# A change to a kernel

A Trainium2 kernel in Tile. Each change is traced through the code before it is run; then its result is given, and at the end why.

## The inputs

From the reference program:

~~~python
kernel_name = 'mk_seq_postln_d1_jaxref_r8_d602ba'
_drawn_inputs = setup_inputs
def setup_inputs(seed: int=0):
    np.random.seed(seed)
    _w = jnp.asarray
    def _L0_attn_setup():
        import jax, jax.numpy as jnp
        import numpy as np
        DIM = 128
        N_HEADS = 16
        B, T = (2, 256)
        key = jax.random.key(seed)
        ks = jax.random.split(key, 9)
        s = 1.0 / np.sqrt(DIM)
        return {'x': jax.random.normal(ks[0], (B, T, DIM), dtype=jnp.float32), 'Wq': jax.random.normal(ks[1], (DIM, DIM), dtype=jnp.float32) * s, 'bq': jnp.zeros((DIM,), dtype=jnp.float32), 'Wk': jax.random.normal(ks[2], (DIM, DIM), dtype=jnp.float32) * s, 'bk': jnp.zeros((DIM,), dtype=jnp.float32), 'Wv': jax.random.normal(ks[3], (DIM, DIM), dtype=jnp.float32) * s, 'bv': jnp.zeros((DIM,), dtype=jnp.float32), 'Wo': jax.random.normal(ks[4], (DIM, DIM), dtype=jnp.float32) * s, 'bo': jnp.zeros((DIM,), dtype=jnp.float32)}
    _L0_attn_in = _L0_attn_setup()
    def _L0_ffn_setup():
        import jax, jax.numpy as jnp
        import numpy as np
        B, S, D, E, F = (2, 128, 128, 14, 256)
        key = jax.random.key(seed)
        k0, k1, k2, k3 = jax.random.split(key, 4)
        h = jax.random.normal(k0, (B, S, D), jnp.float32)
        gate_w = jax.random.normal(k1, (E, D), jnp.float32) * 0.02
        w1 = jax.random.normal(k2, (E, D, F), jnp.float32) * (1.0 / np.sqrt(D).astype(np.float32))
        b1 = jnp.zeros((E, F), jnp.float32)
        w2 = jax.random.normal(k3, (E, F, D), jnp.float32) * (1.0 / np.sqrt(F).astype(np.float32))
        b2 = jnp.zeros((E, D), jnp.float32)
        return {'h': h, 'gate_w': gate_w, 'w1': w1, 'b1': b1, 'w2': w2, 'b2': b2}
    _L0_ffn_in = _L0_ffn_setup()
    _d = {'L0_attn_x': _L0_attn_in['x'], 'L0_attn_Wq': _L0_attn_in['Wq'], 'L0_attn_bq': _L0_attn_in['bq'], 'L0_attn_Wk': _L0_attn_in['Wk'], 'L0_attn_bk': _L0_attn_in['bk'], 'L0_attn_Wv': _L0_attn_in['Wv'], 'L0_attn_bv': _L0_attn_in['bv'], 'L0_attn_Wo': _L0_attn_in['Wo'], 'L0_attn_bo': _L0_attn_in['bo'], 'L0_ffn_gate_w': _L0_ffn_in['gate_w'], 'L0_ffn_w1': _L0_ffn_in['w1'], 'L0_ffn_b1': _L0_ffn_in['b1'], 'L0_ffn_w2': _L0_ffn_in['w2'], 'L0_ffn_b2': _L0_ffn_in['b2']}
    _x0 = _d['L0_attn_x']
    _d['L0_attn_x'] = jax.random.normal(jax.random.fold_in(jax.random.key(seed), 1), (8, 512, 128), dtype=_x0.dtype)
    del _x0
    return _d
def setup_inputs(seed=0):
    import zlib
    import numpy as np
    out = dict(_drawn_inputs(seed))
    spreads = {'L0_attn_bq': (0.0, 0.63),
     'L0_attn_bk': (0.0, 0.8),
     'L0_attn_bv': (0.0, 0.1),
     'L0_attn_bo': (0.0, 0.1),
     'L0_ffn_b1': (0.0, 0.348),
     'L0_ffn_b2': (0.0, 0.1)}
    factors = {}
    for name, (base, spread) in spreads.items():
        noise = np.random.default_rng([zlib.crc32(name.encode()), seed]).standard_normal(out[name].shape)
        drawn = base * np.exp(spread * noise) if base else spread * noise
        out[name] = jnp.asarray(drawn.astype(out[name].dtype))
    for name, factor in factors.items():
        out[name] = (out[name] * factor).astype(out[name].dtype)
    return out
~~~

## The kernel

This version passes the check below. Parts that the changes do not touch are left out, as marked.

~~~python
from contextlib import ExitStack
import concourse.bass as bass
import concourse.tile as tile
from concourse import mybir
from concourse.masks import make_identity
from concourse._compat import with_exitstack
FP = mybir.dt.float32
AF = mybir.ActivationFunctionType
ALU = mybir.AluOpType
AX = mybir.AxisListType
BF = mybir.dt.bfloat16
I32 = mybir.dt.int32
P = 128
HEADS = 16
HD = 8
HS = 32
GH = P // HS
NG = HEADS // GH
PC = 3
KR = PC * PC * HD
KS = KR + PC
RING = 6
LAG = 12
LN_EPS = 1e-5
CLIP = 100.0
NEG = -1.0e30
LOWEST = -3.0e38
BIG = 1.0e6
ROUND = 12582912.0
SB = 2
# ... lines 31 to 49 left out
):
    nc = tc.nc
    B, T, D = x.shape
    E, _, F = w1.shape
    NQ = T // P
    NT = B * NQ
    NFC = F // P
    SCALE = 1.0 / float(D) ** 0.5
    N = B * T
    CAP = N + SB * P
    PW = D + 2
    WW = F + NFC * D + NFC
    BT = SB * P
    EARLY = -(-(2 * (B - 2) * T - E * (BT - 1)) // BT)
    TILES = (2 * N - EARLY * BT + E * (P - 1)) // P
    PAIRS = (TILES - E) // 2
    SINGLES = TILES - 2 * PAIRS
    BLOCKS = [(0, n, SB) for n in range(EARLY)]
# ... lines 68 to 70 left out
    NBLK = len(BLOCKS)
    NU = B * NG
    const = ctx.enter_context(tc.tile_pool(name="const", bufs=1))
    x_v = x.rearrange("b (t p) d -> p (b t) d", p=P)
    out_v = out.rearrange("b (t p) d -> p (b t) d", p=P)
    wnat = const.tile([P, 4, D], FP, tag="wnat", name="wnat")
    for i, w in enumerate((wq, wk, wv, wo)):
        nc.scalar.dma_start(wnat[:, i, :], w)
    x_sb = const.tile([P, NT, D], FP, tag="x_sb", name="x_sb")
    for b in range(B):
        nc.sync.dma_start(x_sb[:, b * NQ : (b + 1) * NQ, :], x_v[:, b * NQ : (b + 1) * NQ, :])
    ident = const.tile([P, P], FP, tag="ident", name="ident")
    make_identity(nc, ident)
    bias_q = const.tile([P, 1], FP, tag="bias_q", name="bias_q")
    bias_k = const.tile([P, 1], FP, tag="bias_k", name="bias_k")
# ... lines 86 to 90 left out
    bv_bc = const.tile([P, D], FP, tag="bv_bc", name="bv_bc")
    bo_bc = const.tile([P, D], FP, tag="bo_bc", name="bo_bc")
    nc.scalar.dma_start(bv_bc, bv.partition_broadcast(P))
    nc.scalar.dma_start(bo_bc, bo.partition_broadcast(P))
    gate_nat = const.tile([E, D], FP, tag="gate_nat", name="gate_nat")
    nc.scalar.dma_start(gate_nat, gate_w)
    b1_nat = const.tile([E * NFC, P], FP, tag="b1_nat", name="b1_nat")
    nc.scalar.dma_start(b1_nat, b1.rearrange("e (c f) -> (e c) f", f=P))
    b2_blk = const.tile([P, NQ, D], FP, tag="b2_blk", name="b2_blk")
# ... lines 100 to 102 left out
    causal_bf = const.tile([P, 2, P], BF, tag="causal_bf", name="causal_bf")
# ... lines 104 to 113 left out
    ident_bf = const.tile([P, P], BF, tag="ident_bf", name="ident_bf")
    make_identity(nc, ident_bf)
    rank = const.tile([P, E], FP, tag="rank", name="rank")
    for e in range(E):
        nc.gpsimd.memset(rank[:, e : e + 1], float(E - e))
    before_bf = const.tile([P, P], BF, tag="before_bf", name="before_bf")
# ... lines 120 to 129 left out
    ones_bf = const.tile([P, P], BF, tag="ones_bf", name="ones_bf")
    nc.gpsimd.memset(ones_bf, 1.0)
    ones = const.tile([P, P], FP, tag="ones", name="ones")
    nc.gpsimd.memset(ones, 1.0)
    power = const.tile([P, NQ], FP, tag="power", name="power")
    nc.gpsimd.memset(power, -0.5)
    def counting(name, shape, pattern, base, mult):
        raw = const.tile([P] + shape, I32, tag=f"{name}_i", name=f"{name}_i")
        nc.gpsimd.iota(raw, pattern=pattern, base=base, channel_multiplier=mult)
        dst = const.tile([P] + shape, FP, tag=name, name=name)
        nc.vector.tensor_copy(dst, raw)
        return dst
    row = counting("row", [1], [[0, 1]], 0, 1)
    base_e = counting("base_e", [E], [[CAP, E]], 0, 0)
    base_w = counting("base_w", [E], [[WW, E]], 0, 0)
    ids = counting("ids", [2, NT], [[N, 2], [P, NT]], 0, 1)
    place = const.tile([P, E], FP, tag="place", name="place")
    nc.vector.tensor_copy(place, base_e)
    wqT = const.tile([P, D], FP, tag="wqT", name="wqT")
    wkT = const.tile([P, D], FP, tag="wkT", name="wkT")
    DE = D + E
    wvX = const.tile([P, DE], FP, tag="wvX", name="wvX")
    woX = const.tile([P, DE], FP, tag="woX", name="woX")
    wvT, woT = wvX[:, 0:D], woX[:, 0:D]
    gate_sum = const.tile([P, E], FP, tag="gate_sum", name="gate_sum")
    gate_bias = const.tile([P, E], FP, tag="gate_bias", name="gate_bias")
    gateT = wvX[:, D:]
    b1T = const.tile([P, E * NFC], FP, tag="b1T", name="b1T")
    v_aug, qr, kr = [], [], []
    for i in range(2):
        va = const.tile([P, NQ, HEADS, HS], FP, tag=f"v_aug{i}", name=f"v_aug{i}")
# ... lines 161 to 163 left out
    minus = const.tile([PC, GH, T], BF, tag="minus", name="minus")
    nc.vector.memset(minus, -1.0)
    ring = const.tile([P, RING, 2, GH, T], BF, tag="ring", name="ring")
    for i in range(RING):
        at = (i - NU % RING) % RING
        qr.append(ring[0:KS, at, 0])
        kr.append(ring[0:KS, at, 1])
        nc.scalar.dma_start(kr[i][KR:KS], minus)
    WR = ring.rearrange("p i s j t -> p (i s j t)").bitcast(FP)
    y_sb = const.tile([P, NT, PW], FP, tag="y_sb", name="y_sb")
    nc.gpsimd.tensor_copy(y_sb[:, :, D + 1], ids[:, 0, :])
    stats = const.tile([P, NT, 2], FP, tag="stats", name="stats")
    w_all = const.tile([P, NT, HS], FP, tag="w_all", name="w_all")
    nc.gpsimd.memset(w_all, 0.0)
    def layernorm_stats(pool, src, t):
        st = pool.tile([P, nc.vector.BN_STATS_DIM], FP, tag="bn", name=f"bn_{t}", bufs=4)
        nc.vector.bn_stats(st, src)
        nc.vector.bn_aggr(stats[:, t, :], st)
    def layernorm_scale(pool, c, n):
        ts = slice(c * NQ, (c + 1) * NQ)
        rstd = pool.tile([P, NQ], FP, tag="rstd", name=f"rstd_{n}_{c}")
        shift = pool.tile([P, NQ], FP, tag="shift", name=f"shift_{n}_{c}")
        nc.gpsimd.tensor_scalar(rstd, stats[:, ts, 1], LN_EPS, 1.0, ALU.add, ALU.mult)
        nc.gpsimd.tensor_tensor(rstd, rstd, power, ALU.pow)
        nc.gpsimd.tensor_tensor(shift, stats[:, ts, 0], rstd, ALU.mult)
        nc.gpsimd.tensor_scalar(shift, shift, -1.0, 0.0, ALU.mult, ALU.add)
        return rstd, shift
    dram = ctx.enter_context(tc.tile_pool(name="dram", bufs=1, space=bass.MemoryType.DRAM))
    XS = dram.tile([E * CAP, PW], FP, tag="XS", name="XS")
    OS = dram.tile([2 * N, D], FP, tag="OS", name="OS")
    scatters = {}
    plan = ctx.enter_context(tc.tile_pool(name="plan", bufs=1))
    into = ctx.enter_context(tc.tile_pool(name="into", bufs=6))
    def scatter(key, dst, idx, src, bound):
        inst = nc.gpsimd.indirect_dma_start(
            dst,
            bass.IndirectOffsetOnAxis(ap=idx, axis=0),
            src,
            None,
            bounds_check=bound,
            oob_is_err=False,
        )
        tc.declare_no_dep(inst.ins, group=key, reason="no two of them write the same row")
        tc.add_to_no_dep_group(key, inst.ins)
        scatters.setdefault(key, []).append(inst.ins)
        return inst
    def after_scatters(inst, those):
        for s in those:
            tc.add_manual_dep(
                inst.ins,
                s.name,
                mybir.DependencyInfo(mybir.DependencyClass.Sync, mybir.DependencyReason.DATA),
                reason="reads what they wrote",
            )
    UN = 5
    BSTEP = NG * UN
    with tc.tile_pool(name="work", bufs=2) as work, tc.tile_pool(
        name="scratch", bufs=2, space=bass.MemoryType.DRAM
    ) as scratch, tc.tile_pool(
        name="ps_m", bufs=2, space=bass.MemoryType.PSUM
    ) as ps_m, ExitStack() as inner, tc.manual_schedule():
        probs = inner.enter_context(tc.tile_pool(name="probs", bufs=6))
        ps_u = inner.enter_context(
            tc.tile_pool(name="ps_u", bufs=3, space=bass.MemoryType.PSUM)
        )
        def bank(name, dt=FP):
            return ps_m.tile([P, 2048 // mybir.dt.size(dt)], dt, tag="bank", name=name)
        def unit(name):
            return ps_u.tile([P, 2, T], FP, tag="unit", name=name)
        wt = bank("wt")
        for i in range(4):
            nc.tensor.transpose(wt[:, i * P : (i + 1) * P], wnat[:, i, :], ident)
        for i, dst in enumerate((wqT, wkT)):
            nc.vector.tensor_copy(
                dst.rearrange("p (g d j) -> p g d j", j=GH, d=HD),
                wt[:, i * P : (i + 1) * P].rearrange("p (g j d) -> p g d j", j=GH, d=HD),
            )
        for i, dst in ((2, wvT), (3, woT)):
            nc.vector.tensor_copy(dst, wt[:, i * P : (i + 1) * P])
        gt = bank("gt")
        nc.tensor.transpose(gt[:, 0:E], gate_nat, ident[:E, :E])
        nc.vector.tensor_copy(gateT, gt[:, 0:E])
        bo_t = bank("bo_t")
        nc.tensor.transpose(bo_t[:, 0:P], bv_bc, ident)
        bvT = work.tile([P, T], FP, tag="num", name="bvT")[:, 0:P]
        nc.vector.tensor_copy(bvT, bo_t[:, 0:P])
        nc.tensor.matmul(bo_t[:, P : 2 * P], bvT, woT, start=True, stop=True)
        nc.vector.tensor_tensor(bo_bc, bo_bc, bo_t[:, P : 2 * P], ALU.add)
        nc.tensor.transpose(bo_t[:, 2 * P : 3 * P], bo_bc, ident)
        boT = work.tile([P, T], FP, tag="num", name="boT")[:, 0:P]
        nc.vector.tensor_copy(boT, bo_t[:, 2 * P : 3 * P])
        gp = bank("gp")
        for i, w in enumerate((wnat[:, 3, :], boT, ones)):
            nc.tensor.matmul(gp[:, i * P : i * P + E], w, gateT, start=True, stop=True)
        for i, dst in enumerate((woX[:, D:], gate_bias, gate_sum)):
            nc.vector.tensor_copy(dst, gp[:, i * P : i * P + E])
        bt = bank("bt")
        nc.tensor.transpose(bt[:, 0 : E * NFC], b1_nat, ident[: E * NFC, : E * NFC])
        nc.vector.tensor_copy(b1T, bt[:, 0 : E * NFC])
        jobs = {}
        def at(step, fn, *args):
            jobs.setdefault(step, []).append((fn, args))
        xTs, attns, pieces = {}, {}, {}
        def load_xT(b):
            tp = bank(f"xt_{b}")
            for t in range(NQ):
                nc.tensor.transpose(tp[:, t * P : (t + 1) * P], x_sb[:, b * NQ + t, :], ident)
            xTs[b] = work.tile([P, T], FP, tag="xT", name=f"xT_{b}")
            nc.scalar.copy(xTs[b], tp)
        xgs, lgs = {}, {}
        def wide_bank(name):
            ps = bank(name)
            return ps[:, 0 : 2 * DE].rearrange("p (t w) -> p t w", w=DE)
        def values(b):
            xgs[b] = work.tile([P, NQ, E], FP, tag="xg", name=f"xg_{b}", bufs=4)
            for half in range(2):
                vp = wide_bank(f"v_{b}_{half}")
                ts = slice(2 * half, 2 * half + 2)
                for t in range(2):
                    nc.tensor.matmul(
                        vp[:, t, :],
                        xTs[b][:, (2 * half + t) * P : (2 * half + t + 1) * P],
                        wvX,
                        start=True,
                        stop=True,
                    )
                nc.scalar.copy(
# ... lines 291 to 297 left out
        def split(step, b, w, bias, nm):
            ps = bank(f"{nm}_{b}")
            nc.tensor.matmul(ps, w, xTs[b], start=True, stop=True)
            pc = work.tile([P, PC, T], BF, tag=f"{nm}pc", name=f"{nm}pc_{b}", bufs=1)
            nc.scalar.activation(pc[:, 0, :], ps, AF.Identity, bias=bias)
            rest = work.tile([P, T], FP, tag=f"{nm}rest", name=f"{nm}rest_{b}", bufs=1)
# ... lines 304 to 306 left out
            sc = scratch.tile([NG * HD, PC, GH, T], BF, tag=f"{nm}sc", name=f"{nm}sc_{b}")
            pieces[nm, b] = sc
            def store(cs):
                for c in cs:
                    nc.sync.dma_start(sc[:, c].rearrange("d j t -> d j t"), pc[:, c, :])
            def others():
                nc.scalar.copy(pc[:, 1, :], rest)
                nc.vector.tensor_tensor(pc[:, 2, :], rest, pc[:, 1, :], ALU.subtract)
            if step < 0:
                others()
                store(range(PC))
            else:
                at(step + 1, others)
                at(step + 1, store, (0,))
                at(step + 2, store, (1, 2))
        def load_rows(u):
            b, g = divmod(u, NG)
            q, k = (
                pieces[nm, b][g * HD : (g + 1) * HD].rearrange("d c j t -> d c (j t)")
# ... lines 326 to 339 left out
        def scores(ps, col, u, j, qb, first):
            W = (qb + 1) * P
            nc.tensor.matmul(
                ps[:, col : col + W],
                qr[u % RING][0:KR, j, qb * P : (qb + 1) * P],
                kr[u % RING][0:KR, j, :W],
                start=first,
                stop=False,
                skip_group_check=True,
            )
        def mask(out, n):
            nc.tensor.matmul(
                out,
                ident_bf,
                causal_bf[:, 0:n, :],
                start=False,
                stop=True,
                skip_group_check=True,
            )
        def front(u, i):
            if i == 0:
                marks[u] = work.tile([P, GH, 8], FP, tag="mx", name=f"mx_{u}")
            mx = marks[u]
            ps = unit(f"f_{u}_{i}")
            for half in range(2):
                bk = ps[:, half, :]
                if i == 0:
                    for s in range(2):
                        scores(bk, s * 2 * P, u, 2 * half + s, 1, s == 0)
                    mask(bk.rearrange("p (s k) -> p s k", s=2)[:, :, P:], 2)
                elif i < 3:
                    j = 2 * (i - 1) + half
                    scores(bk, 0, u, j, 2, True)
                    scores(bk, 3 * P, u, j, 0, False)
                    mask(bk[:, 2 * P :].rearrange("p (s k) -> p s k", s=2), 2)
                else:
                    scores(bk, 0, u, 2 * (i - 3) + half, 3, True)
                    mask(bk[:, 3 * P :].unsqueeze(1), 1)
            if i == 0:
                nc.vector.reduce_max(
                    mx[:, :, 5], ps.rearrange("p b (s k) -> p (b s) k", s=2), axis=AX.X
                )
            elif i < 3:
                j = 2 * (i - 1)
                nc.vector.reduce_max(
                    mx[:, j : j + 2, 1:5],
                    ps.rearrange("p b (s k) -> p b s k", k=P),
                    axis=AX.X,
                )
            else:
                j = 2 * (i - 3)
                nc.vector.reduce_max(mx[:, j : j + 2, 7], ps, axis=AX.X)
            if i == 2:
                nc.vector.reduce_max(mx[:, :, 6], mx[:, :, 1:4], axis=AX.X)
        def shift_pieces(u):
            mx = marks.pop(u)[:, :, 4:8]
            mp = work.tile([P, PC, GH, NQ], BF, tag="mp", name=f"mp_{u}")
            rest = work.tile([P, GH, NQ], FP, tag="mrest", name=f"mrest_{u}")
            nc.gpsimd.tensor_copy(mp[:, 0], mx)
            nc.gpsimd.tensor_tensor(rest, mx, mp[:, 0], ALU.subtract)
            nc.gpsimd.tensor_copy(mp[:, 1], rest)
            nc.gpsimd.tensor_tensor(mp[:, 2], rest, mp[:, 1], ALU.subtract)
            marks[u] = mp
        def shift_rows(u):
            mp = marks.pop(u)
            n = PC * NQ * GH
            tp = bank(f"mt_{u}", BF)
            nc.tensor.transpose(tp[:n, :P], mp.rearrange("p c j q -> p (c j q)"), ident_bf)
            mt = work.tile([n, P], BF, tag="mt", name=f"mt_{u}")
            nc.scalar.copy(mt, tp[:n, :P])
            nc.sync.dma_start(
                qr[u % RING][KR:KS].rearrange("c j (q t) -> c (j q) t", t=P),
                mt,
            )
        avs, pts, outs, sums = {}, {}, {}, {}
        QUICK = B - 2
        PLAN = (12, 13, 14, 15, 16, 16, 20)
        def shifted(ps, col, u, j, kb, first):
            W = T - kb * P
            nc.tensor.matmul(
                ps[:, col : col + W],
                kr[u % RING][:, j, kb * P : (kb + 1) * P],
                qr[u % RING][:, j, kb * P :],
                start=first,
                stop=True,
                skip_group_check=True,
            )
        def select(pt, view, n):
            nc.gpsimd.affine_select(
                out=view,
                in_=view,
                pattern=[[0, k] for k in n] + [[1, P]],
                compare_op=ALU.is_ge,
                fill=0.0,
                base=0,
                channel_multiplier=-1,
            )
        def back(u, i):
            ps = unit(f"b_{u}_{i}")
            for half in range(2):
                bk = ps[:, half, :]
                if i < 2:
                    shifted(bk, 0, u, 2 * i + half, 0, True)
                elif i < 4:
                    j = 2 * (i - 2) + half
                    shifted(bk, 0, u, j, 1, True)
                    shifted(bk, 3 * P, u, j, 3, False)
                else:
                    for s in range(2):
                        shifted(bk, s * 2 * P, u, 2 * half + s, 2, s == 0)
            pt = probs.tile([P, 2, T], FP, tag="pt", name=f"pt_{u}_{i}")
            nc.scalar.activation(pt, ps, AF.Exp, scale=SCALE)
            if i < 2:
                select(pt, pt[:, :, 0:P], (2,))
            elif i < 4:
                for c in (0, 3):
                    select(pt, pt[:, :, c * P : (c + 1) * P], (2,))
            else:
                select(pt, pt.rearrange("p b (s k) -> p (b s) k", s=2)[:, :, 0:P], (4,))
            pts[u, i] = pt
        def product(u, kb):
            b, g = divmod(u, NG)
            if kb == 0:
                avs[u] = bank(f"av_{u}")
            W = T - kb * P
            for j in range(GH):
                if kb == 2:
                    p = pts[u, 4][:, j // 2, j % 2 * 2 * P :][:, :W]
                else:
                    first = 0 if kb == 0 else 2
                    p = pts[u, first + j // 2][:, j % 2, (3 * P if kb == 3 else 0) :][:, :W]
                nc.tensor.matmul(
                    avs[u][HS * j : HS * (j + 1), kb * P :],
                    v_aug[b % 2][:, kb, g * GH + j, :],
# ... lines 474 to 477 left out
        def evacuate(u):
            outs[u] = work.tile([P, T], FP, tag="oT", name=f"oT_{u}", bufs=3)
            nc.scalar.copy(outs[u], avs.pop(u))
            b, g = divmod(u, NG)
            if b < QUICK:
                if g == 0:
                    sums[b] = scratch.tile([NG, P, T], FP, tag="osc", name=f"osc_{b}")
                nc.sync.dma_start(sums[b][g], outs.pop(u))
        RW = HEADS * T // P
        def divisors(b):
            sc = sums[b].rearrange("g (j s) t -> (g j) s t", s=HS)
            den = work.tile([P, RW], FP, tag="den", name=f"den_{b}")
            for i in range(P // RW):
                rows = slice(i * HEADS // 2, (i + 1) * HEADS // 2)
                nc.sync.dma_start(
                    den[i * RW : (i + 1) * RW, :],
                    sc[rows, HD, :].rearrange("h (c t) -> h c t", t=RW),
                )
            num = work.tile([P, T], FP, tag="num", name=f"num_{b}")
            nc.sync.dma_start(num, sc[:, 0:HD, :])
            outs["n", b] = num, den
        def invert(b):
            num, den = outs["n", b]
            nc.vector.reciprocal(den, den)
            rd = scratch.tile([HEADS, T], FP, tag="rd", name=f"rd_{b}")
            nc.sync.dma_start(rd.rearrange("h (c t) -> (h c) t", t=RW), den)
            rec = work.tile([P, T], FP, tag="recT", name=f"recT_{b}", bufs=1)
            nc.sync.dma_start(rec, rd.unsqueeze(1).to_broadcast([HEADS, HD, T]))
            outs["n", b] = num, rec
        def multiply(b):
            num, rec = outs.pop(("n", b))
            eng = nc.gpsimd if b < B - 3 else nc.vector
            eng.tensor_tensor(num, num, rec, ALU.mult)
            outs["a", b] = num, outs.pop(("x", b))
        def divide(u):
            b, g = divmod(u, NG)
            oT = outs.pop(u)
            tr = bank(f"tr_{u}")
            for qb in range(NQ):
                nc.tensor.transpose(
                    tr[:, qb * P : (qb + 1) * P], oT[:, qb * P : (qb + 1) * P], ident
                )
            tr_v = tr.rearrange("p (q j s) -> p q j s", j=GH, s=HS)
            rec = work.tile([P, NQ, GH, 1], FP, tag="rec", name=f"rec_{u}")
            nc.vector.reciprocal(rec, tr_v[:, :, :, HD : HD + 1])
            if g == 0:
                attns[b] = work.tile(
                    [P, NQ, NG, GH, HD], FP, tag="attn", name=f"attn_{b}", bufs=1
                )
            nc.vector.tensor_tensor(
                attns[b][:, :, g],
                tr_v[:, :, :, 0:HD],
                rec.to_broadcast([P, NQ, GH, HD]),
                ALU.mult,
            )
        def project(b):
            attn = attns.pop(b)
            tp = bank(f"at_{b}")
            for qb in range(NQ):
                nc.tensor.transpose(
                    tp[:, qb * P : (qb + 1) * P],
                    attn[:, qb].rearrange("p g j d -> p (g j d)"),
                    ident,
                )
            aT = work.tile([P, T], FP, tag="aT", name=f"aT_{b}", bufs=1)
            nc.scalar.copy(aT, tp)
            outs["a", b] = aT, outs.pop(("x", b))
        def add_bias(b):
            xb = work.tile([P, NQ, D], FP, tag="xb", name=f"xb_{b}")
            nc.gpsimd.tensor_tensor(
                xb,
                x_sb[:, b * NQ : (b + 1) * NQ, :],
                bo_bc.unsqueeze(1).to_broadcast([P, NQ, D]),
                ALU.add,
            )
            outs["x", b] = xb
        def residual(b):
            aT, xb = outs.pop(("a", b))
            lgs[b] = work.tile([P, NQ, E], FP, tag="lg", name=f"lg_{b}")
            xg = xgs.pop(b)
            for half in range(2):
                op = wide_bank(f"op_{b}_{half}")
                ts = slice(2 * half, 2 * half + 2)
                for t in range(2):
                    nc.tensor.matmul(
                        op[:, t, :],
                        aT[:, (2 * half + t) * P : (2 * half + t + 1) * P],
                        woX,
                        start=True,
                        stop=True,
                    )
                nc.vector.tensor_tensor(
                    y_sb[:, b * NQ + 2 * half : b * NQ + 2 * half + 2, 0:D],
                    op[:, :, 0:D],
                    xb[:, ts, :],
                    ALU.add,
                )
                nc.vector.tensor_tensor(lgs[b][:, ts, :], op[:, :, D:], xg[:, ts, :], ALU.add)
        def statistics(b, blocks):
            for qb in blocks:
                layernorm_stats(work, y_sb[:, b * NQ + qb, 0:D], b * NQ + qb)
        def load_weights(e):
            at_e = WR[:, e * WW : (e + 1) * WW]
            nc.sync.dma_start(at_e[:, 0:F], w1[e])
            nc.sync.dma_start(
                at_e[:, F : F + NFC * D].rearrange("p (c d) -> p c d", c=NFC),
                w2[e].rearrange("(c p) d -> p c d", p=P),
            )
            nc.vector.tensor_copy(at_e[:, F + NFC * D :], b1T[:, e * NFC : (e + 1) * NFC])
        def route(b):
            ts = slice(b * NQ, (b + 1) * NQ)
            def rt(name, shape, dt=FP):
                return work.tile([P] + shape, dt, tag=name, name=f"{name}_{b}")
            def over_e(a):
                return a.to_broadcast([P, NQ, E])
# ... lines 593 to 604 left out
            def normalise(blocks):
                for i in blocks:
                    t = b * NQ + i
                    nc.scalar.activation(
                        y_sb[:, t, 0:D],
                        y_sb[:, t, 0:D],
                        AF.Identity,
                        bias=shift[:, i : i + 1],
                        scale=rstd[:, i : i + 1],
                    )
# ... lines 615 to 631 left out
            second = work.tile([P, NQ, PW], FP, tag="second", name=f"second_{b}")
# ... lines 633 to 691 left out
        def fill_place():
            place_i = plan.tile([P, E], I32, tag="place_i", name="place_i")
            nc.vector.tensor_copy(place_i, place)
            return place_i
        def fill(place_i, e):
            eng = (nc.sync, nc.scalar)[e % 2]
            to = eng.value_load(
                place_i[0:1, e : e + 1], min_val=e * CAP, max_val=e * CAP + N
            )
            inst = eng.dma_start(
                XS[bass.ds(to, BT), :].rearrange("(p s) w -> p s w", s=SB),
                y_sb[:, 0:SB, :],
            )
            tc.declare_no_dep(inst.ins, group="XS", reason="no two of them write the same row")
            tc.add_to_no_dep_group("XS", inst.ins)
            scatters.setdefault("XS", []).append(inst.ins)
        def planning(n, base, count, blocks, tiles, limit=None):
            size = float(tiles * P)
            def pl(name, shape=(E,), dt=FP, bufs=1):
                return plan.tile([P, *shape], dt, tag=name, name=f"{name}_{n}", bufs=bufs)
# ... lines 712 to 766 left out
            if count is not None:
                valid = pl("valid", (P,))
                nc.vector.tensor_copy(valid, bp[:, 2 * P : 3 * P])
                yield
                beyond = pl(f"beyond_{tiles}", (tiles, P))
                for s in range(tiles):
                    nc.vector.tensor_scalar(
                        beyond[:, s, :], valid, float(s * P), row, ALU.subtract, ALU.is_le
# ... lines 775 to 778 left out
        bases = [
            plan.tile([P, E], FP, tag=f"base_{n}", name=f"base_{n}") for n in range(2)
        ]
        def in_blocks(name, count, size, shift):
            n = plan.tile([P, E], FP, tag=name, name=name)
            nc.vector.tensor_scalar(
                n, count, 1.0 / size, shift + 0.25 / size, ALU.mult, ALU.add
            )
            nc.vector.tensor_scalar(n, n, ROUND, -ROUND, ALU.add, ALU.add)
            return n
        def tokens(n, base):
            count = plan.tile([P, E], FP, tag=f"count_{n}", name=f"count_{n}")
            nc.vector.tensor_tensor(count, place, base, ALU.subtract)
            return count
        def plan_early():
            full = in_blocks("full", tokens(0, base_e), BT, -0.5)
            yield from planning(0, base_e, None, full, SB, EARLY)
        def plan_late():
            for n, tiles, limit in ((1, SB, PAIRS), (2, 1, None)):
                count = tokens(n, bases[n - 1])
                left = in_blocks(f"left_{n}", count, P, (P - 1.0) / P - 0.5)
                if n == 1:
                    left = in_blocks("pairs", left, SB, -0.5)
                yield from planning(n, bases[n - 1], count, left, tiles, limit)
                yield
        def step_of(u, i):
            return u * UN + i
        def proceed(step, steps, pace):
            for _ in range(pace):
                if next(steps, steps) is steps:
                    return
            at(step + 1, proceed, step + 1, steps, pace)
        for e in range(E):
            place_of = ((e + 1) * WW - 1) // (GH * T)
            at(step_of(NU - RING + place_of, UN) + LAG + 3, load_weights, e)
        for b in range(B):
            s0 = (b - 1) * BSTEP
# ... lines 816 to 820 left out
            for g in range(NG):
                u = b * NG + g
                at(max(step_of(u - RING, UN) + LAG, s0 + (10, 13, 15, 18)[g], -1), load_rows, u)
        for u in range(NU):
            b, g = divmod(u, NG)
            f, k = step_of(u, 0), step_of(u, 0) + LAG
            at(f + 4, shift_pieces, u)
            at(f + 7, shift_rows, u)
# ... lines 829 to 832 left out
            at(k + 6, evacuate, u)
            if b >= QUICK and u < NU - 1:
                at(k + 7, divide, u)
            if g < NG - 1:
                continue
            if b < QUICK:
# ... lines 839 to 841 left out
                at(k + 15, multiply, b)
                r = k + (17 if b == QUICK - 1 else 22)
            elif b < B - 1:
                at(k + 3, add_bias, b)
                at(k + 8, project, b)
                r = k + 9
            else:
                at(k, add_bias, b)
                break
            at(r, residual, b)
            if b == QUICK - 1:
                at(r, statistics, b, range(NQ))
                at(r + 2, proceed, r + 2, route(b), 1)
            elif b < QUICK:
                at(r + 1, statistics, b, (0, 1))
                at(r + 2, statistics, b, (2, 3))
                at(r + 3, proceed, r + 3, route(b), 1)
            else:
                at(r + 1, statistics, b, range(NQ))
                at(r + 2, proceed, r + 2, route(b), 2)
            if b == B - 3:
                early = plan_early()
                for n in PLAN:
                    at(r + n, next, early, None)
                r_early = r + PLAN[-1] + 1
        blocks = {}
        def load(i):
            of, n, tiles = BLOCKS[i]
            at_row = nc.sync.value_load(
                wheres[of][0:1, 0, n : n + 1], min_val=0, max_val=E * CAP - tiles * P
            )
            xb = into.tile([P, SB, PW], FP, tag="xb", name=f"bxb_{i}")[:, 0:tiles, :]
            inst = nc.sync.dma_start(
                xb, XS[bass.ds(at_row, tiles * P), :].rearrange("(s p) w -> p s w", p=P)
            )
            if i == 0:
                early_rows = scatters["XS"][: 2 * NQ * (B - 2)]
                assert len(early_rows) == 2 * NQ * (B - 2)
                after_scatters(inst, early_rows)
            if i < EARLY:
                tc.declare_no_dep(
                    inst.ins,
                    group="XS",
                    keep=early_rows if i == 0 else (),
                    reason="rows of the first sequences, and behind the first load",
                )
                tc.add_to_no_dep_group("XS", inst.ins)
            elif i == EARLY:
                after_scatters(inst, scatters["XS"])
            blocks[i] = [xb]
        AHEAD = 4
        for i in range(AHEAD):
            at(r_early, load, i)
        s = -2
        while s < NU * UN + LAG + 1 or s + 1 in jobs:
            s += 1
            if 0 <= s - LAG < NU * UN:
                back(*divmod(s - LAG, UN))
            if 0 <= s < NU * UN:
                front(*divmod(s, UN))
            for fn, args in jobs.pop(s, ()):
                fn(*args)
        inner.close()
        ffn = inner.enter_context(tc.tile_pool(name="ffn", bufs=3, reuse_waits="tile"))
        ps_x, ps_h, ps_o = (
            inner.enter_context(
                tc.tile_pool(
                    name=n, bufs=2, space=bass.MemoryType.PSUM, reuse_waits="tile"
                )
            )
            for n in ("ps_x", "ps_h", "ps_o")
        )
        def weights(i):
            of, n, _ = BLOCKS[i]
            at_w = nc.scalar.value_load(
                wheres[of][0:1, 1, n : n + 1], min_val=0, max_val=(E - 1) * WW
            )
            wt = ffn.tile([P, WW], FP, tag="wt", name=f"wt_{i}", bufs=4)
            nc.scalar.copy(wt, WR[:, bass.ds(at_w, WW)])
            blocks[i].insert(1, wt)
        def turn(i):
            of, n, tiles = BLOCKS[i]
            xb = blocks[i][0]
            tp = ps_x.tile([P, BT], FP, tag="x", name=f"x_{i}")[:, 0 : tiles * P]
            for s in range(tiles):
                nc.tensor.transpose(tp[:, s * P : (s + 1) * P], xb[:, s, 0:D], ident)
            xT = ffn.tile([P, BT], FP, tag="xT", name=f"bxT_{i}")[:, 0 : tiles * P]
            nc.vector.tensor_copy(xT, tp)
            to = xb[:, :, D + 1]
            if of:
                to = ffn.tile([P, SB], FP, tag="to", name=f"bto_{i}")[:, 0:tiles]
                nc.vector.tensor_tensor(to, xb[:, :, D + 1], beyonds[of][:, :, n], ALU.max)
            to_i = ffn.tile([P, SB], I32, tag="to_i", name=f"bto_i_{i}", bufs=NBLK)[:, 0:tiles]
            nc.vector.tensor_copy(to_i, to)
            blocks[i] += [xT, to_i]
        def expert_in(i):
            xb, wt, xT, to_i = blocks[i]
            hp = ps_h.tile([P, NFC, BT], FP, tag="h", name=f"h_{i}")[:, :, 0 : xT.shape[1]]
            hT = ffn.tile([P, NFC, BT], FP, tag="hT", name=f"hT_{i}")[:, :, 0 : xT.shape[1]]
            for f in range(NFC):
                nc.tensor.matmul(
                    hp[:, f, :], wt[:, f * P : (f + 1) * P], xT, start=True, stop=True
                )
            for f in range(NFC):
                c = F + NFC * D + f
                nc.scalar.activation(
                    hT[:, f, :], hp[:, f, :], AF.Gelu, bias=wt[:, c : c + 1]
                )
            blocks[i].append(hT)
        def expert_out(i):
            xb, wt, xT, to_i, hT = blocks.pop(i)
            op = ps_o.tile([P, SB, D], FP, tag="o", name=f"o_{i}")
            ob = ffn.tile([P, SB, D], FP, tag="ob", name=f"ob_{i}", bufs=8)
            tiles = BLOCKS[i][2]
            for s in range(tiles):
                for f in range(NFC):
                    nc.tensor.matmul(
                        op[:, s, :],
                        hT[:, f, s * P : (s + 1) * P],
                        wt[:, F + f * D : F + (f + 1) * D],
                        start=(f == 0),
                        stop=(f == NFC - 1),
                    )
            for s in range(tiles):
                nc.vector.tensor_scalar(
                    ob[:, s, :], op[:, s, :], xb[:, s, D : D + 1], 0.0, ALU.mult, ALU.add
                )
                scatter("OS", OS[:, :], to_i[:, s : s + 1], ob[:, s, :], 2 * N - 1)
        acc = z_sb = x_sb
        def biases(c):
            ts = slice(c * NQ, (c + 1) * NQ)
            wp = bank(f"wp_{c}")
            nc.tensor.transpose(
                wp[:, 0:P],
                w_all[:, ts, :].rearrange("p t s -> p (t s)"),
                ident,
            )
            wT = ffn.tile([P, P], FP, tag="wT", name=f"wT_{c}")
            nc.vector.tensor_copy(wT, wp[:, 0:P])
            bp = bank(f"bp_{c}")
            nc.tensor.matmul(
                bp, wT, b2_blk.rearrange("p t d -> p (t d)"), start=True, stop=True
            )
            nc.vector.tensor_tensor(
                acc[:, ts, :],
                bp.rearrange("p (t d) -> p t d", d=D),
                y_sb[:, ts, 0:D],
                ALU.add,
            )
        def begin(i):
            weights(i)
            turn(i)
        u, b = NU - 1, B - 1
        last_route = route(b)
        def go_on(n):
            for _ in range(n):
                next(last_route, None)
        def fills(es):
            for e in es:
                fill(place_i, e)
        begin(0)
        divide(u)
        begin(1)
        project(b)
        expert_in(0)
        residual(b)
        statistics(b, range(NQ))
        for i in range(NBLK):
            if i + AHEAD < NBLK:
                load(i + AHEAD)
            if i < 3:
                go_on(1)
            if i == 3:
                place_i = fill_place()
                late = plan_late()
                fills(range(0, 4))
                go_on(4)
            if i == 4:
                fills(range(4, 8))
                go_on(4)
            if i + 2 < NBLK:
                begin(i + 2)
            if i < 3:
                go_on(1)
            for _ in range(2 if i == 3 else i in (4, 5, 7, 8, 9, 10)):
                next(late)
            if i + 1 < NBLK:
                expert_in(i + 1)
            if i < 3:
                go_on(1)
            if i == 5:
                fills(range(8, E))
            if 3 <= i < 11:
                next(late, None)
            expert_out(i)
            if i >= 12 and i % 4 == 0 and (i - 12) // 4 < B:
                biases((i - 12) // 4)
        for steps in (last_route, late):
            assert next(steps, steps) is steps
        out_k = OS.rearrange("(k t p) d -> k p t d", k=2, p=P)
        got, sums, scales = {}, {}, {}
        def gather(c):
            got[c] = []
            for k, eng in enumerate((nc.sync, nc.scalar)):
                o = ffn.tile([P, NQ, D], FP, tag=f"o{k}", name=f"o{k}_{c}", bufs=6)
                inst = eng.dma_start(o, out_k[k][:, c * NQ : (c + 1) * NQ, :])
                if c == 0:
                    after_scatters(inst, scatters["OS"])
                got[c].append(o)
        def add_up(c):
            sums[c] = bank(f"sum_{c}").rearrange("p (t d) -> p t d", d=D)
            parts = acc[:, c * NQ : (c + 1) * NQ, :], *got.pop(c)
            for i, part in enumerate(parts):
                nc.tensor.matmul(sums[c], ident, part, start=(i == 0), stop=(i == 2))
        def residual_2(c):
            ts = slice(c * NQ, (c + 1) * NQ)
            z = z_sb[:, ts, :]
            nc.vector.tensor_scalar(z, sums.pop(c), CLIP, -CLIP, ALU.min, ALU.max)
            nc.vector.tensor_tensor(z, z, y_sb[:, ts, 0:D], ALU.add)
            for i in range(NQ):
                layernorm_stats(ffn, z_sb[:, c * NQ + i, :], c * NQ + i)
            scales[c] = layernorm_scale(ffn, c, 1)
        def store(c):
            rstd, shift = scales.pop(c)
            for i in range(NQ):
                t = c * NQ + i
# ... lines 1068 to 1075 left out
            nc.sync.dma_start(out_v[:, ts, :], z_sb[:, ts, :])
        inner.close()
        ffn = inner.enter_context(tc.tile_pool(name="tail", bufs=3, reuse_waits="tile"))
        for c in range(6):
# ... lines 1080 to 1088 left out
_INS = [
# ... lines 1090 to 1104 left out
_OUTS = [((8, 512, 128), "float32")]
def kernel(**inputs):
# ... lines 1107 to 1110 left out
    from concourse.bass_utils import run_bass_kernel_spmd as _run
    nc = _bacc.Bacc("TRN2", target_bir_lowering=False, num_devices=1)
    arrays, args = {}, []
    for name in _INS:
        a = _np.ascontiguousarray(inputs[name])
        arrays[f"in_{name}_dram"] = a
        args.append(nc.dram_tensor(f"in_{name}_dram", a.shape, _mybir.dt.from_np(a.dtype), kind="ExternalInput").ap())
    for i, (shape, dtype) in enumerate(_OUTS):
        dt = _mybir.dt.from_np(_np.dtype(dtype))
        args.append(nc.dram_tensor(f"out_{i}_dram", shape, dt, kind="ExternalOutput").ap())
    with _tile.TileContext(nc) as tc:
        kernel_body(tc, *args)
    r = _run(nc, [arrays], core_ids=[0])
    got = tuple(r.results[0][f"out_{i}_dram"] for i in range(len(_OUTS)))
    return got[0]
~~~

## The check

Each version is built for the chip and then run in the instruction-level simulator with its race detector on. The run must end, and the outputs must be finite and agree with the reference within bounds. A version can fail by a data race, a semaphore race, a deadlock, NaN or inf, wrong values, a read of memory that it has not written, or a refusal by the build. The simulator fills memory that was never written with NaN and refuses most reads of bytes that still belong to an earlier tile. Tile gives a tile its slot at its first write; tiles of one tag take their slots in the order in which the code first writes them, while other ready work may be reordered; a deadlock over slots is found when the kernel is built. The race detector takes semaphore waits and drains, with what follows from them, as order. Queue order serves between TensorE's matmuls and transposes, except in the row-tile case below; on another engine it does not order a compute instruction's write after an earlier compute instruction's read, whatever the distance. It also counts as data races, when nothing orders them, two engines on one PSUM bank and 32-partition quadrant, reads included; two matmuls from different row tiles of one tiling mode into one bank and quadrant; and two Pool instructions in which different Q7 cores both read or both write the same 16 partitions, the cores being counted from each operand's start partition. A wait on an engine's compute instruction covers its earlier compute instructions. Most reads of SBUF or PSUM bytes last written under another tensor's name are refused, padding included.

## Change 1, to the kernel above

~~~diff
--- before.py
+++ after.py
@@ -222,8 +222,11 @@
     ) as scratch, tc.tile_pool(
         name="ps_m", bufs=2, space=bass.MemoryType.PSUM
     ) as ps_m, ExitStack() as inner, tc.manual_schedule():
-        probs = inner.enter_context(tc.tile_pool(name="probs", bufs=6))
-        ps_u = inner.enter_context(
+        FIRST = 2
+        first = inner.enter_context(tc.tile_pool(name="first", bufs=1))
+        held = inner.enter_context(ExitStack())
+        probs = held.enter_context(tc.tile_pool(name="probs", bufs=6))
+        ps_u = held.enter_context(
             tc.tile_pool(name="ps_u", bufs=3, space=bass.MemoryType.PSUM)
         )
         def bank(name, dt=FP):
@@ -413,7 +416,8 @@
             )
         avs, pts, outs, sums = {}, {}, {}, {}
         QUICK = B - 2
-        PLAN = (12, 13, 14, 15, 16, 16, 20)
+        TURNED = 2
+        PLAN = (16, 17, 18, 18, 19, 20, 21)
         def shifted(ps, col, u, j, kb, first):
             W = T - kb * P
             nc.tensor.matmul(
@@ -435,21 +439,39 @@
                 channel_multiplier=-1,
             )
         def back(u, i):
+            on_pe = u >= NU - TURNED
+            def hide(out):
+                if on_pe:
+                    nc.tensor.matmul(
+                        out,
+                        causal_bf[:, 0, :],
+                        ident_bf,
+                        start=False,
+                        stop=True,
+                        skip_group_check=True,
+                    )
             ps = unit(f"b_{u}_{i}")
             for half in range(2):
                 bk = ps[:, half, :]
                 if i < 2:
                     shifted(bk, 0, u, 2 * i + half, 0, True)
+                    hide(bk[:, 0:P])
                 elif i < 4:
                     j = 2 * (i - 2) + half
                     shifted(bk, 0, u, j, 1, True)
                     shifted(bk, 3 * P, u, j, 3, False)
+                    hide(bk[:, 0:P])
+                    hide(bk[:, 3 * P :])
                 else:
                     for s in range(2):
                         shifted(bk, s * 2 * P, u, 2 * half + s, 2, s == 0)
+                    for s in range(2):
+                        hide(bk[:, s * 2 * P : (s * 2 + 1) * P])
             pt = probs.tile([P, 2, T], FP, tag="pt", name=f"pt_{u}_{i}")
             nc.scalar.activation(pt, ps, AF.Exp, scale=SCALE)
-            if i < 2:
+            if on_pe:
+                pass
+            elif i < 2:
                 select(pt, pt[:, :, 0:P], (2,))
             elif i < 4:
                 for c in (0, 3):
@@ -858,7 +880,7 @@
                 at(r + 3, proceed, r + 3, route(b), 1)
             else:
                 at(r + 1, statistics, b, range(NQ))
-                at(r + 2, proceed, r + 2, route(b), 2)
+                at(r + 4, proceed, r + 4, route(b), 2)
             if b == B - 3:
                 early = plan_early()
                 for n in PLAN:
@@ -889,49 +911,32 @@
             elif i == EARLY:
                 after_scatters(inst, scatters["XS"])
             blocks[i] = [xb]
-        AHEAD = 4
-        for i in range(AHEAD):
-            at(r_early, load, i)
-        s = -2
-        while s < NU * UN + LAG + 1 or s + 1 in jobs:
-            s += 1
-            if 0 <= s - LAG < NU * UN:
-                back(*divmod(s - LAG, UN))
-            if 0 <= s < NU * UN:
-                front(*divmod(s, UN))
-            for fn, args in jobs.pop(s, ()):
-                fn(*args)
-        inner.close()
-        ffn = inner.enter_context(tc.tile_pool(name="ffn", bufs=3, reuse_waits="tile"))
-        ps_x, ps_h, ps_o = (
-            inner.enter_context(
-                tc.tile_pool(
-                    name=n, bufs=2, space=bass.MemoryType.PSUM, reuse_waits="tile"
-                )
-            )
-            for n in ("ps_x", "ps_h", "ps_o")
-        )
         def weights(i):
             of, n, _ = BLOCKS[i]
             at_w = nc.scalar.value_load(
                 wheres[of][0:1, 1, n : n + 1], min_val=0, max_val=(E - 1) * WW
             )
-            wt = ffn.tile([P, WW], FP, tag="wt", name=f"wt_{i}", bufs=4)
+            pool = first if i % (2 * FIRST) < FIRST else ffn
+            wt = pool.tile([P, WW], FP, tag="wt", name=f"wt_{i}", bufs=FIRST)
             nc.scalar.copy(wt, WR[:, bass.ds(at_w, WW)])
             blocks[i].insert(1, wt)
         def turn(i):
             of, n, tiles = BLOCKS[i]
             xb = blocks[i][0]
-            tp = ps_x.tile([P, BT], FP, tag="x", name=f"x_{i}")[:, 0 : tiles * P]
+            if i < FIRST:
+                tp = bank(f"x_{i}")[:, 0 : tiles * P]
+            else:
+                tp = ps_x.tile([P, BT], FP, tag="x", name=f"x_{i}")[:, 0 : tiles * P]
             for s in range(tiles):
                 nc.tensor.transpose(tp[:, s * P : (s + 1) * P], xb[:, s, 0:D], ident)
-            xT = ffn.tile([P, BT], FP, tag="xT", name=f"bxT_{i}")[:, 0 : tiles * P]
+            pool, k = (first, FIRST) if i < FIRST else (ffn, 3)
+            xT = pool.tile([P, BT], FP, tag="xT", name=f"bxT_{i}", bufs=k)[:, 0 : tiles * P]
             nc.vector.tensor_copy(xT, tp)
             to = xb[:, :, D + 1]
             if of:
                 to = ffn.tile([P, SB], FP, tag="to", name=f"bto_{i}")[:, 0:tiles]
                 nc.vector.tensor_tensor(to, xb[:, :, D + 1], beyonds[of][:, :, n], ALU.max)
-            to_i = ffn.tile([P, SB], I32, tag="to_i", name=f"bto_i_{i}", bufs=NBLK)[:, 0:tiles]
+            to_i = first.tile([P, SB], I32, tag="to_i", name=f"bto_i_{i}", bufs=NBLK)[:, 0:tiles]
             nc.vector.tensor_copy(to_i, to)
             blocks[i] += [xT, to_i]
         def expert_in(i):
@@ -967,6 +972,34 @@
                     ob[:, s, :], op[:, s, :], xb[:, s, D : D + 1], 0.0, ALU.mult, ALU.add
                 )
                 scatter("OS", OS[:, :], to_i[:, s : s + 1], ob[:, s, :], 2 * N - 1)
+        def begin(i):
+            weights(i)
+            turn(i)
+        AHEAD = 4
+        START = 3
+        for i in range(AHEAD):
+            at(r_early, load, i)
+        for i in range(FIRST):
+            at(r_early + START + i, begin, i)
+        s = -2
+        while s < NU * UN + LAG + 1 or s + 1 in jobs:
+            s += 1
+            if 0 <= s - LAG < NU * UN:
+                back(*divmod(s - LAG, UN))
+            if 0 <= s < NU * UN:
+                front(*divmod(s, UN))
+            for fn, args in jobs.pop(s, ()):
+                fn(*args)
+        held.close()
+        ffn = held.enter_context(tc.tile_pool(name="ffn", bufs=3, reuse_waits="tile"))
+        ps_x, ps_h, ps_o = (
+            held.enter_context(
+                tc.tile_pool(
+                    name=n, bufs=2, space=bass.MemoryType.PSUM, reuse_waits="tile"
+                )
+            )
+            for n in ("ps_x", "ps_h", "ps_o")
+        )
         acc = z_sb = x_sb
         def biases(c):
             ts = slice(c * NQ, (c + 1) * NQ)
@@ -988,9 +1021,6 @@
                 y_sb[:, ts, 0:D],
                 ALU.add,
             )
-        def begin(i):
-            weights(i)
-            turn(i)
         u, b = NU - 1, B - 1
         last_route = route(b)
         def go_on(n):
@@ -999,41 +1029,43 @@
         def fills(es):
             for e in es:
                 fill(place_i, e)
-        begin(0)
+        expert_in(0)
         divide(u)
-        begin(1)
+        expert_in(1)
+        expert_out(0)
         project(b)
-        expert_in(0)
-        residual(b)
-        statistics(b, range(NQ))
         for i in range(NBLK):
             if i + AHEAD < NBLK:
                 load(i + AHEAD)
-            if i < 3:
+            if 1 <= i < 4:
                 go_on(1)
-            if i == 3:
+            if i == 4:
                 place_i = fill_place()
                 late = plan_late()
                 fills(range(0, 4))
                 go_on(4)
-            if i == 4:
+            if i == 5:
                 fills(range(4, 8))
                 go_on(4)
             if i + 2 < NBLK:
                 begin(i + 2)
-            if i < 3:
+            if 1 <= i < 4:
                 go_on(1)
-            for _ in range(2 if i == 3 else i in (4, 5, 7, 8, 9, 10)):
+            for _ in range(2 if i == 4 else i in (5, 6, 8, 9, 10, 11)):
                 next(late)
-            if i + 1 < NBLK:
+            if 0 < i < NBLK - 1:
                 expert_in(i + 1)
-            if i < 3:
+            if 1 <= i < 4:
                 go_on(1)
-            if i == 5:
+            if i == 6:
                 fills(range(8, E))
-            if 3 <= i < 11:
+            if 4 <= i < 12:
                 next(late, None)
-            expert_out(i)
+            if i > 0:
+                expert_out(i)
+            else:
+                residual(b)
+                statistics(b, range(NQ))
             if i >= 12 and i % 4 == 0 and (i - 12) // 4 < B:
                 biases((i - 12) // 4)
         for steps in (last_route, late):
~~~

### Trace

1. The diff, hunk by hunk.
   - Pools: `first` (bufs=1) is new. `probs` and `ps_u` move into a nested stack `held`.
   - `PLAN` moves later; `TURNED = 2` is new.
   - `back`: for u >= 30, matmuls `hide` replace `select`.
   - Route of b=6 starts at r+4, not r+2.
   - `weights` and `turn` choose a pool by block number; `to_i` lives in `first`; blocks 0 and 1 use a `bank`.
   - `begin(0)` and `begin(1)` become jobs. `held.close()` replaces `inner.close()`.
   - Tail loop: route, fills and late planning shift by one trip; experts 0 and 1 start earlier.

2. Constants. B=8, NU=32, UN=5, LAG=12, E=14, WW=514. EARLY = ceil(2574/256) = 11, TILES=55, PAIRS=20, SINGLES=15. These suggest 46 blocks, though the later `BLOCKS` lines are left out.

3. Is `hide` correct? It computes `causal_bf[:, 0, :]`.T @ I, so element [k, q] is causal[q, k]. `front` adds `ident_bf`.T @ causal into [q, k]. The transposed mask is what the [k, q] layout of `shifted` needs. Regions: i<2 masks 0:128, i in 2..3 masks 0:128 and 384:512, i=4 masks 0:128 and 256:384. These are the columns `select` covered. `mask(..., n=1)` in `front` uses index 0 as the causal block, so the index is right.

4. Does PSUM accumulate as meant? In each bank the first `shifted` has start=True and the second has False on columns whose bits are clear, so it overwrites. `hide` follows with start=False on columns just written, so it adds. The PSUM page of the Trainium skill states that a matmul without `first_mm` adds where the bit is set and that `last_mm` has no effect, so the earlier stop=True is harmless. Scores plus -1e30, times 0.088, give exp = 0. Operands are bf16 in SBUF, output fp32 in PSUM: legal. Contractions of 75 and 128 rows both start at partition 0, so no distinct 32-row tiles meet in one bank.

5. Who writes `pt` for u >= 30? `activation` writes all of [P, 2, T]; `product` reads it. The Pool in-place pass disappears together with its dependency, and nothing else reads its result.

6. Names. `weights` and `turn` mention `ffn` and `ps_x`, which are bound after the schedule loop. For i=0,1, `i % 4 < 2` and `i < FIRST` select `first` and `bank`, and the conditional expressions never evaluate the unbound names. BLOCKS 0 and 1 have `of` 0, so `to` is a view of `xb`.

7. Step numbers. For b=5: u=23, k=127, r=144. Early planning runs at 160..165; `r_early` = 166. Loads are at 166; `begin` at 169 and 170. The loop runs through s=173, so all are reached.

8. Does early planning see the wrong `place`? Its first call, at 160, reads `place` through `tokens(0, base_e)`. For b=6: u=27, k=147, r=156, so its route starts at 160 too. The call at 160 was inserted in trip b=5, ahead of b=6's `proceed`, so it is traced first. `full` therefore holds counts of sequences 0..5, matching the 48 `early_rows`. Route 5 started at 146 and gains time over the old 156. The first load is one step later than before, while route 6 begins two steps later, so the 48-scatter prefix is not disturbed by the move.

9. Are expert weights in `WR` by 169? Physical slots 0..3 hold 14*514 = 7196 fp32, four slots of 2048 each. The last `load_weights` uses place_of 3: 150+12+3 = 165. Units 30 and 31 occupy slots 4 and 5. Their last row writes are earlier: `load_rows(31)` at 142, `shift_rows(31)` at 162. The copy at 169 follows every writer of `WR`, and its bounded range ends at 7196.

10. PSUM. Before: ps_m 2 banks, ps_u 6. After `held.close()`: 2 plus 2+2+2. Blocks 0 and 1 take a `bank`, read by one vector copy immediately. `av_31` takes a slot only at 172, after both, and holds it until `evacuate` at 173, just as `av` coexisted with `mt` before. Whether hidden parts of `route` hold a bank across a yield cannot be seen.

11. SBUF. `first` takes wt 2*2080 + xT 2*1024 + to_i 46*32 = 7680 B. Front phase: 24576 + 7680 = 32256. The old FFN phase held wt 8320, xT 3072, to 96, to_i 1472, hT 6144, ob 8192, wT 1536 = 28832, so the peak grows by about 3.4 KB. Printed const, into and work tiles come to roughly 167 KB, so about 13 KB remains for hidden const, plan and route tiles. That total cannot be formed.

12. Slots in the tail. `wt`: block 4 reuses block 0's slot, begun at i=2 after `expert_out(0)`. Block 5 is begun at i=3 after `expert_out(1)` at i=1; block 6, at i=4, follows `expert_out(2)`. `xb` has 6 slots: load(6) at i=2 follows `expert_out(0)`, load(7) at i=3 follows `expert_out(1)`. No cycle. `expert_in` covers 0, 1, then 2..45; `expert_out` covers 0, then 1..45.

13. Late planning moved a trip, but load(11) still sits at the head of i=7. Calls before it: old 3+2+2+1 = 8, new 3+2+2 = 7. Is `wheres[1]` set after seven? Early planning is called seven times and then load(0) reads `wheres[0]`. The same generator body therefore sets its entry within seven calls, unless it did so in the omitted count branch, which the early plan skips. Seven suffice. `beyonds[1]` comes perhaps one call later, at i=7; `turn(11)` is at i=9. Totals are 16 calls in both versions, and the last plain `next` is still call 15, so the exhaustion asserts are unchanged.

14. Route 7: `residual` and `statistics` run at the end of i=0, the first `go_on` at i=1. Nine calls precede `fill_place`, as before, and 17 occur in total by i=5. The last fills are at i=6, before load(11)'s `after_scatters(inst, scatters["XS"])`. `biases` begins at i=12.

15. Stack order: `held.close()` pops probs and ps_u above `first`; the final `inner.close()` pops the refilled `held`, then `first`. That is last in, first out.

16. Weighing: nothing printed fails. The riskiest access is load(11)'s `wheres[1]` read with one planning call fewer, closed by the seven-entry `PLAN` ahead of `at(r_early, load, i)`. Hidden SBUF totals and banks inside `route` are the remaining risk. The forecast is a pass.

Verdict before the run: it passes the check (chance of passing: 79 in 100).

### Result

The version passed the check. It also gave the right result on a Trainium2 chip.

## Why change 1 passed

A near version failed with a data race:

~~~text
RaceCondition: Single-core race (core 0)
WRITE(OS_183) without proper synchronization with prior op WRITE(OS_183) that updates DMASW2_49 to 176, but this WRITE only waited on DMASW2_49 >= 160. Both are SDMA packets (numbered per (queue, engine) ring, over the whole run, in the order their producers registered them): prior is packet #82 on SWDGE queue 0 (qPoolDynamic) engine 3; current is packet #87 on SWDGE queue 0 (qPoolDynamic) engine 13: different SDMA engines of one queue, and nothing but a waited semaphore orders packets across engines. Remedy: wait the earlier DMA's semaphore before issuing the later one, or keep every packet o [cut]
[cut]
~~~

From that version to this one:

~~~diff
--- before.py
+++ after.py
@@ -930,6 +930,6 @@
             for s in range(tiles):
                 nc.tensor.transpose(tp[:, s * P : (s + 1) * P], xb[:, s, 0:D], ident)
-            pool, n = (first, FIRST) if i < FIRST else (ffn, 3)
-            xT = pool.tile([P, BT], FP, tag="xT", name=f"bxT_{i}", bufs=n)[:, 0 : tiles * P]
+            pool, k = (first, FIRST) if i < FIRST else (ffn, 3)
+            xT = pool.tile([P, BT], FP, tag="xT", name=f"bxT_{i}", bufs=k)[:, 0 : tiles * P]
             nc.vector.tensor_copy(xT, tp)
             to = xb[:, :, D + 1]
@@ -1032,35 +1032,39 @@
         expert_in(0)
         divide(u)
+        expert_in(1)
+        expert_out(0)
         project(b)
-        residual(b)
-        statistics(b, range(NQ))
         for i in range(NBLK):
             if i + AHEAD < NBLK:
                 load(i + AHEAD)
-            if i < 3:
+            if 1 <= i < 4:
                 go_on(1)
-            if i == 3:
+            if i == 4:
                 place_i = fill_place()
                 late = plan_late()
                 fills(range(0, 4))
                 go_on(4)
-            if i == 4:
+            if i == 5:
                 fills(range(4, 8))
                 go_on(4)
             if i + 2 < NBLK:
                 begin(i + 2)
-            if i < 3:
+            if 1 <= i < 4:
                 go_on(1)
-            for _ in range(2 if i == 3 else i in (4, 5, 7, 8, 9, 10)):
+            for _ in range(2 if i == 4 else i in (5, 6, 8, 9, 10, 11)):
                 next(late)
-            if i + 1 < NBLK:
+            if 0 < i < NBLK - 1:
                 expert_in(i + 1)
-            if i < 3:
+            if 1 <= i < 4:
                 go_on(1)
-            if i == 5:
+            if i == 6:
                 fills(range(8, E))
-            if 3 <= i < 11:
+            if 4 <= i < 12:
                 next(late, None)
-            expert_out(i)
+            if i > 0:
+                expert_out(i)
+            else:
+                residual(b)
+                statistics(b, range(NQ))
             if i >= 12 and i % 4 == 0 and (i - 12) // 4 < B:
                 biases((i - 12) // 4)
~~~

The easiest thing to break was the meaning of `n` in `turn`. `of, n, tiles = BLOCKS[i]` makes it the block's number within its plan, and later `beyonds[of][:, :, n]` picks that block's mask. The change adds a per-block buffer count between these lines. Here it is bound as `pool, k = (first, FIRST) if i < FIRST else (ffn, 3)`, so `n` survives.

The near version wrote `pool, n = ...`. Every block with nonzero `of` (11 to 45) then read mask column 3. Rows past an expert's tokens, which `ALU.max` should push beyond `2 * N - 1`, likely kept row numbers copied by `fill` from `y_sb`, or lay over another plan's rows. Their scatters then hit rows of `OS` that real tokens also write.

`scatter` declares these DMAs free of dependence because "no two of them write the same row", so Tile adds no wait between them for a shared row. The message reports this: WRITE against WRITE on `OS_183`, both on the Pool queue, on SDMA engines 3 and 13. It names no blocks, so the exact pair is not known. The rename rests on the printed code. The shifted tail schedule also differs between the versions, but each block is still scattered once, so it explains no repeated row. The rename alone was not run.

The trace in hindsight. The trace reached the pass but not the main risk: step 6 examined names bound late (`ffn`, `ps_x`) and never asked whether the new `pool, k` binding leaves `n` intact for `beyonds`. Step 13 tested when `beyonds[1]` is ready, not which column is read. Its recount holds: 8 calls before against 7 now ahead of load(11), 16 in total in both. Steps 3, 8, 10, 11 and 13 leaned on left-out lines: the fill of `causal_bf`, the body of `route`, the hidden tiles, and where `wheres` is set. The pass settles the space doubt, the bank doubt and the seven-call doubt for this build and run.

To carry over. When an edit adds an unpacking assignment inside a function, check that no name it binds is read further down with its earlier meaning, above all an index into a mask that keeps dependence-free scatters on distinct rows.
